# A change to a kernel

A Trainium2 kernel in raw Bass. Each change is traced through the code before it is run; then its result is given, and at the end why.

## The inputs

From the reference program:

~~~python
kernel_name = 'mk_flamingo_gated_d1_seqx_r8_f94d82'
~~~

The reference program's inputs, by name, type and shape:

~~~text
x: float32 [64, 128, 128]
ctx_1024: float32 [64, 77, 128]
g_xattn: float32 [1]
g_ffn: float32 [1]
L0_xattn_Wk: float32 [128, 128]
L0_xattn_Wq: float32 [128, 128]
L0_xattn_Wv: float32 [128, 128]
L0_ffn_sim_matrix: float32 [128, 16]
L0_ffn_gates: float32 [16]
L0_ffn_q_proj: float32 [16, 128, 128]
L0_ffn_k_proj: float32 [16, 128, 128]
L0_ffn_v_proj: float32 [16, 128, 128]
L0_ffn_o_proj: float32 [16, 128, 128]
~~~

## The kernel

This version passes the check below. Parts that the changes do not touch are left out, as marked.

~~~python
from contextlib import ExitStack
import concourse.bass as bass
from concourse import mybir
ALU = mybir.AluOpType
ACT = mybir.ActivationFunctionType
F32 = mybir.dt.float32
F16 = mybir.dt.float16
U32 = mybir.dt.uint32
I32 = mybir.dt.int32
AX_X = mybir.AxisListType.X
P = 128
G = 4
Q, K, V, O = range(4)
EPS = 1e-5
X_UP = 4096.0
W_UP = 16384.0
W_SLOTS = 4
F_SLOTS = 4
Z_SLOTS = 8
G_SLOTS = 3
LEAD = 4
O_READY = 7
Y_FIRST = 8
X_HEAD = 3
P_HEAD = 2
S_PAD = 96
GATE_STEPS = 12
EXP_AT = 8
QUAD = 4
PAIRS_Y = 8
Y_PAIRS = ((0, 0, 2), (0, 2, 2), (1, 0, 0), (1, 2, 2), (2, 0, 2), (2, 2, 2), (3, 0, 2), (3, 2, 0))
Y_PAIRS_LAST = ((0, 0, 2), (0, 2, 0), (1, 0, 2), (1, 2, 0), (2, 0, 2), (2, 2, 1), (3, 0, 2), (3, 2, 2))
def flamingo_gated_moe_attention(nc, x, ctx_in, g_xattn, g_ffn, Wk, Wq, Wv, sim_matrix, gates,
                                 q_proj, k_proj, v_proj, o_proj, out):
    B, T, C = x.shape
    _, S, _ = ctx_in.shape
    E = sim_matrix.shape[1]
    assert T == P and C == P and E == 16 and B % G == 0
    NG = B // G
    N = G * P
    X_LOADS = [0, G, 2 * G, B // 4, B // 2, 3 * B // 4, B]
    RSQRT_C = float(P) ** -0.5
    PAIRS = E // 2
    with ExitStack() as ctx:
        def sb(name, shape, dt=F32):
            return ctx.enter_context(nc.sbuf_tensor(name, shape, dt))
        def psum(name):
            return ctx.enter_context(nc.psum_tensor(name, [P, N], F32))
        def sem(name):
            return ctx.enter_context(nc.semaphore(name))
        x_all = sb("x_all", [P, B, C])
        ctx_g = sb("ctx_g", [S, G, C])
        w_hi = sb("w_hi", [P, 4, E, P], F16)
        w_lo = sb("w_lo", [P, 4, E, P], F16)
        stage = sb("stage", [P, 4, E, P])
        zq = sb("zq", [P, 2, Z_SLOTS, N], F16)
        zq_full = sb("zq_full", [P, F_SLOTS, N])
        wq_bc = sb("wq_bc", [P, W_SLOTS, 2, N])
        ident = sb("ident", [P, P])
        ones = sb("ones", [P, P])
        iota_i = sb("iota_i", [P, E], I32)
        iota_f = sb("iota_f", [P, E])
        minus_half = sb("minus_half", [P, G])
        plus_half = sb("plus_half", [P, E])
        gx = sb("gx", [P, 1])
# ... lines 66 to 78 left out
        m_kq = sb("m_kq", [P, P])
        wvT = sb("wvT", [P, P])
        wmax = sb("wmax", [P, 4])
        wmax_t = sb("wmax_t", [4, 1])
        wmax_d = sb("wmax_d", [4, 4])
        wmax_all = sb("wmax_all", [P, 4])
        w_pow = sb("w_pow", [P, 4])
        w_up = sb("w_up", [P, 4])
        score_scale = sb("score_scale", [P, 1])
        out_scale = sb("out_scale", [P, 1])
        bn1 = sb("bn1", [P, G, 6])
        mv1 = sb("mv1", [P, G, 2])
        rstd1 = sb("rstd1", [P, G])
        shift1 = sb("shift1", [P, G])
        xn = sb("xn", [P, G, C])
        xnT = sb("xnT", [P, N])
        ctxT = sb("ctxT", [P, G * S])
        kxT = sb("kxT", [P, G * S])
        nmax_x = sb("nmax_x", [P, G])
        px = sb("px", [P, G, S_PAD])
        px_blk = sb("px_blk", [P, 3, G, 32])
        px_mix = sb("px_mix", [S, 4, G, 32])
        px_rows = nc.dram_tensor("px_rows", [4, 32, 3 * P], F32, kind="Internal").ap()
        sum_x = sb("sum_x", [P, G])
        rsum_x = sb("rsum_x", [P, G])
        pxT = sb("pxT", [S, N])
        vx = sb("vx", [S, N])
        bn2 = sb("bn2", [P, G, 6])
        mv2 = sb("mv2", [P, G, 2])
# ... lines 108 to 127 left out
        blk_rows = nc.dram_tensor("blk_rows", [3, 4, 32, N], F32, kind="Internal").ap()
# ... lines 129 to 133 left out
        w_rows = nc.dram_tensor("w_rows", [NG, E * G, P], F32, kind="Internal").ap()
        qT = sb("qT", [P, N])
        kT = sb("kT", [P, N])
        vT = sb("vT", [P, N])
        v_sb = sb("v_sb", [P, G, P])
        nmax_c = sb("nmax_c", [P, G])
        pc = sb("pc", [P, G, P])
        sum_c = sb("sum_c", [P, G])
        rsum_c = sb("rsum_c", [P, G])
        rs_d = sb("rs_d", [P, G])
        pcT = sb("pcT", [P, 4, G, 32])
        oT = sb("oT", [P, 2, 2, N], F16)
        y_sc = sb("y_sc", [P, 2, 2, QUAD, P])
        y_rest = sb("y_rest", [P, 2, P])
        acc = [psum("acc_q"), psum("acc_k"), psum("acc_v")]
        y0 = psum("y0")
        x2T_p = psum("x2T_p")
        oT_p = psum("oT_p")
        m0 = psum("m0")
        m1 = psum("m1")
        x_in = [sem(f"x_in{c}") for c in range(len(X_LOADS) - 1)]
        ctx_loaded = sem("ctx_loaded")
        kq_in = sem("kq_in")
        small_in = sem("small_in")
        proj_in = [sem(f"proj_in{m}") for m in range(4)]
        out_stored = sem("out_stored")
        pool_set = sem("pool_set")
        consts = sem("consts")
        tanh_done = sem("tanh_done")
        m_kq_done = sem("m_kq_done")
        wvT_done = sem("wvT_done")
        prep_pe = sem("prep_pe")
        prep_dve = sem("prep_dve")
        sn_step = sem("sn_step")
        share_step = sem("share_step")
# ... lines 169 to 182 left out
        ctxT_ps = sem("ctxT_ps")
        ctxT_sb = sem("ctxT_sb")
        kxT_ps = sem("kxT_ps")
# ... lines 186 to 198 left out
        x1_done = sem("x1_done")
# ... lines 200 to 230 left out
        cexp_done = sem("cexp_done")
# ... lines 232 to 246 left out
        def wait(eng, s, count):
            if count > 0:
                eng.wait_ge(s, count)
        def cap(groups):
            return min(groups, NG)
        def has(g):
            return 0 <= g < NG
        def passes(body):
            for i in range(NG + 2):
                body(i)
        def zq_at(i, s):
            g, e = (i, s + LEAD) if s < E - LEAD else (i + 1, s - E + LEAD)
            return [(g, e)] if has(g) else []
        END_Y_BANKS = ((y0, oT_p), (m0, m1), (acc[Q], acc[K]), (acc[V], x2T_p))
        def end_fill(g, p):
            return g == NG - 2 and p >= PAIRS_Y // 2
        def y_banks(g, p):
            if g == NG - 1:
                return END_Y_BANKS[p % 4]
            return END_Y_BANKS[2 + p % 2] if end_fill(g, p) else END_Y_BANKS[0]
        def y_pairs(g):
            return Y_PAIRS_LAST if g == NG - 1 else Y_PAIRS
        def y_at(i, s):
            if s % 2 == 1 or i >= NG:
                return []
            g, p = (i - 1, (s - Y_FIRST) // 2) if s >= Y_FIRST else (i - 2, (s + E - Y_FIRST) // 2)
            return [(g, p)] if has(g) else []
        def on_dve(g, p):
            return y_pairs(g)[p][2] > 0
        def added(g, p):
            return QUAD * (12 * g + sum(pair[2] for pair in y_pairs(g)[:p]))
        def scaled(g, p):
            return 4 * g + sum(2 - pair[2] for pair in y_pairs(g)[:p])
        def wait_y_read(eng, g, p):
            if y_pairs(g)[p][2] > 0:
                wait(eng, y_added, added(g, p + 1))
            if y_pairs(g)[p][2] < 2:
                wait(eng, y_scaled, scaled(g, p + 1))
        def wait_y_summed(eng, g, p):
            b = y_pairs(g)[p][1]
            same = [n for n in range(p) if y_pairs(g)[n][1] == b and (g < NG - 1 or on_dve(g, n))]
            if not same:
                wait(eng, x1_done, g + 1)
            elif on_dve(g, same[-1]):
                wait(eng, y_added, added(g, same[-1] + 1))
            else:
                wait(eng, y_pool_added, QUAD * scaled(g, same[-1] + 1))
        def wait_zq_low(eng, g, e):
            wait(eng, zq_lo_pool, E * g + e + 1)
        def wait_used(eng, g, e, used, last):
            if e == E - 1:
                wait(eng, last, g + 1)
            else:
                wait(eng, used, (E - 1) * g + e + 1)
        def before(g, e, slots):
            return (g, e - slots) if e >= slots else (g - 1, E + e - slots)
        def rows(t, g, b):
            return t[:, bass.ds(G * g + b, 1), :].rearrange("p a c -> p (a c)")
        def tok(b):
            return slice(b * P, (b + 1) * P)
        MAX_AT, SHARE_AT = (0, 2), ((0, 4), (0, 6))
        HIGH_AT = (0, 9)
        LOW_AT = (0, 11)
        @block.sync
        def _(sp):
            x_v = x.rearrange("b n c -> n b c")
            c_v = ctx_in.rearrange("b s c -> s b c")
            o_v = out.rearrange("b n c -> n b c")
            def load_x(c):
                seqs = slice(X_LOADS[c], X_LOADS[c + 1])
                sp.dma_start(x_all[:, seqs, :], x_v[:, seqs, :]).then_inc(x_in[c], 16)
            load_x(0)
            sp.dma_start(ctx_g[:], c_v[:, 0:G, :]).then_inc(ctx_loaded, 16)
            sp.dma_start(wq_sb[:], Wq).then_inc(kq_in, 16)
            sp.dma_start(wk_sb[:], Wk).then_inc(kq_in, 16)
            def load_weights(m, w):
                sp.dma_start(stage[:, m], w.rearrange("e c h -> c e h")).then_inc(proj_in[m], 16)
            def load_context(g):
                sp.wait_ge(ctxT_ps, g)
                sp.dma_start(ctx_g[:], c_v[:, bass.ds(G * g, G), :]).then_inc(ctx_loaded, 16)
            def blocks_out(n, src, done):
                sp.dma_start(blk_rows[n].rearrange("i t r -> (i t) r"),
                             src[:].rearrange("p j b n -> p (j b n)")).then_inc(done, 16)
            def blocks_in(n, dst, done):
                for j in range(4):
                    sp.dma_start(dst[32 * j:32 * (j + 1)].rearrange("t i b n -> t i (b n)"),
                                 blk_rows[n, :, :, P * j:P * (j + 1)].rearrange("i t r -> t i r")).then_inc(done, 16)
            def weight_rows(g):
                wait(sp, w_blk_done, g + 1)
                for i in range(4):
                    sp.dma_start(w_rows[g, :, 32 * i:32 * (i + 1)].rearrange("(k c) t -> c k t", k=2),
                                 w_blk[32 * i:32 * (i + 1)]).then_inc(w_rows_in, 16)
                wait(sp, w_rows_in, 64 * (g + 1))
            def spread(g, j, ring, done, full_done):
                wait(sp, full_done, E * g + 2 * (j - W_SLOTS + 1))
                src = w_rows[bass.ds(g, 1), 2 * G * j:2 * G * (j + 1), :].rearrange("a r n -> (a r n)")
                sp.dma_start(ring[:, j % W_SLOTS].rearrange("p e n -> p (e n)"),
                             src.partition_broadcast(P)).then_inc(done[j % W_SLOTS], 16)
            def spread_q(g, j):
                if has(g):
                    spread(g, j, wq_bc, wq_in, zq_full_done)
            def store(g):
                wait(sp, y_added, added(g + 1, 0))
                wait(sp, y_pool_added, QUAD * scaled(g + 1, 0))
                sp.dma_start(o_v[:, bass.ds(G * g, G), :], x_all[:, bass.ds(G * g, G), :]).then_inc(out_stored, 16)
            def store_last():
                wait(sp, y_added, added(NG - 1, PAIRS_Y - 1))
                sp.dma_start(o_v[:, B - 4:B - 2, :], x_all[:, B - 4:B - 2, :]).then_inc(out_stored, 16)
                wait(sp, y_added, added(NG - 1, PAIRS_Y) + 1)
                sp.dma_start(o_v[:, B - 2:B, :], x_all[:, B - 2:B, :]).then_inc(out_stored, 16)
            def head():
                sp.wait_ge(kq_in, 16 * 2)
                load_weights(Q, q_proj)
                load_context(1)
                load_weights(K, k_proj)
                load_weights(V, v_proj)
                load_x(1)
                load_weights(O, o_proj)
                load_x(2)
                load_context(2)
                weight_rows(0)
                for j in range(W_SLOTS):
                    spread_q(0, j)
                for j in (4, 5):
                    spread_q(0, j)
            def body(i):
                g1, g2, gc, gd = i + 2, i + 1, i - 1, i - 2
                for s in range(E):
# ... lines 375 to 412 left out
                        n = g1 - P_HEAD
                        wait(sp, px_blk_done, n + 1)
                        wait(sp, px_mix_in, 48 * n)
                        sp.dma_start(px_rows.rearrange("i t r -> (i t) r"),
                                     px_blk[:].rearrange("p j b n -> p (j b n)")).then_inc(px_blk_out, 16)
                        wait(sp, px_blk_out, 16 * (n + 1))
                        wait(sp, pxT_sb, g1)
                        for j in range(3):
                            keys = min(32, S - 32 * j)
                            sp.dma_start(px_mix[32 * j:32 * j + keys].rearrange("t i b n -> t i (b n)"),
                                         px_rows[:, 0:keys, P * j:P * (j + 1)].rearrange("i t r -> t i r")
                                         ).then_inc(px_mix_in, 16)
                    if s == 14:
                        spread_q(g2, 4)
                    if s == 15:
                        spread_q(g2, 5)
            head()
            passes(body)
            store_last()
            sp.wait_ge(out_stored, 16 * (NG + 1))
        @block.gpsimd
        def _(pool):
            nc.gpsimd.memset(ident[:], 0.0).then_inc(pool_set, 1)
            nc.gpsimd.memset(ones[:], 1.0)
            nc.gpsimd.memset(px[:], 0.0).then_inc(pool_set, 1)
            nc.gpsimd.memset(y_rest[:], 0.0)
            nc.gpsimd.memset(wmax[:], 0.0)
            nc.gpsimd.memset(minus_half[:], -0.5)
            nc.gpsimd.memset(plus_half[:], 0.5)
            nc.gpsimd.iota(iota_i[:], pattern=[[1, E]], base=0, channel_multiplier=0).then_inc(pool_set, 1)
            pool.wait_ge(pool_set, 3)
            nc.gpsimd.affine_select(out=ident[:], in_=ident[:], compare_op=ALU.not_equal, fill=1.0, base=0,
                                    pattern=[[-1, P]], channel_multiplier=1).then_inc(consts, 1)
            def setup_norms():
                pool.wait_ge(prep_dve, 3)
                nc.gpsimd.tensor_tensor(sim_nrm[:], sim_sq[:], plus_half[:], ALU.pow).then_inc(nrm_root, 1)
            def first_rstd(g):
                wait(pool, bn1_done, 2 * g + 2)
                wait(pool, xn_done, g)
                nc.gpsimd.tensor_scalar(shift1[:], mv1[:, :, 0], -1.0, None, ALU.mult)
                nc.gpsimd.tensor_scalar(rstd1[:], mv1[:, :, 1], EPS, None, ALU.add).then_inc(rstd1_step, 1)
                wait(pool, rstd1_step, 3 * g + 1)
                nc.gpsimd.tensor_tensor(rstd1[:], rstd1[:], minus_half[:], ALU.pow).then_inc(rstd1_step, 1)
                wait(pool, rstd1_step, 3 * g + 2)
                nc.gpsimd.tensor_tensor(shift1[:], shift1[:], rstd1[:], ALU.mult).then_inc(rstd1_step, 1)
            def second_rstd(g):
                wait(pool, bn2_done, 2 * g + 2)
                wait(pool, x2_done, g)
                nc.gpsimd.tensor_scalar(shift2[:], mv2[:, :, 0], -1.0, None, ALU.mult)
                nc.gpsimd.tensor_scalar(rstd2[:], mv2[:, :, 1], EPS, None, ALU.add).then_inc(rstd2_step, 1)
                wait(pool, rstd2_step, 3 * g + 1)
                nc.gpsimd.tensor_tensor(rstd2[:], rstd2[:], minus_half[:], ALU.pow).then_inc(rstd2_step, 1)
                wait(pool, rstd2_step, 3 * g + 2)
                nc.gpsimd.tensor_tensor(shift2[:], shift2[:], rstd2[:], ALU.mult).then_inc(rstd2_step, 1)
            def second_norm(g):
                wait(pool, rnorm_done, g)
                nc.gpsimd.tensor_scalar(norm2[:], mv2[:, :, 1], float(C), None, ALU.mult).then_inc(norm_step, 1)
                wait(pool, norm_step, 3 * g + 1)
                nc.gpsimd.tensor_tensor(norm2[:], norm2[:], plus_half[:, 0:G], ALU.pow).then_inc(norm_step, 1)
                wait(pool, norm_step, 3 * g + 2)
                nc.gpsimd.tensor_tensor(norm2[:], norm2[:], rstd2[:], ALU.mult).then_inc(norm_step, 1)
            def zq_low(g, e):
                wait(pool, zq_hi_done, E * g + e + 1)
                nc.gpsimd.tensor_tensor(zq[:, 1, e % Z_SLOTS, :], zq_full[:, e % F_SLOTS, :],
                                        zq[:, 0, e % Z_SLOTS, :], ALU.subtract).then_inc(zq_lo_pool, 1)
            def y_pool_add(g, p):
                _, b0, first = y_pairs(g)[p]
                n = scaled(g, p)
                wait(pool, y_scaled, scaled(g, p + 1))
                if g < NG - 1:
                    wait_y_summed(pool, g, p)
                done = QUAD * n
                for j in range(QUAD):
                    for b in range(first, 2):
                        wait(pool, y_pool_added, done - (1 - first))
                        total = rows(x_all, g, b0 + b) if g < NG - 1 else y_rest[:, b, :]
                        nc.gpsimd.tensor_tensor(total, y_sc[:, n // 2 % 2, b, j, :], total,
                                                ALU.add).then_inc(y_pool_added, 1)
                        done += 1
            def head():
                first_rstd(0)
                setup_norms()
                second_rstd(0)
                second_norm(0)
                first_rstd(1)
                for e in range(LEAD - 1):
                    zq_low(0, e)
                second_rstd(1)
                zq_low(0, LEAD - 1)
                first_rstd(2)
# ... lines 503 to 524 left out
        def _(act):
# ... lines 526 to 530 left out
            def constants():
                act.wait_ge(small_in, 16 * 5)
                nc.scalar.activation(sig[:], gates_b[:], ACT.Sigmoid)
                nc.scalar.activation(tanh_x[:], gx[:], ACT.Tanh)
                nc.scalar.activation(tanh_f[:], gf[:], ACT.Tanh).then_inc(tanh_done, 1)
                act.wait_ge(tanh_done, 1)
                act.wait_ge(prep_pe, 2)
                nc.scalar.activation(wvT[:], acc[K][:, 0:P], ACT.Copy, scale=tanh_x[:]).then_inc(wvT_done, 1)
                nc.scalar.activation(exp_0[:], tanh_f[:], ACT.Exp)
            def weight_high(m):
                act.wait_ge(scales_done, 1 if m < O else 2)
                nc.scalar.activation(w_hi[:, m], stage[:, m], ACT.Copy,
                                     scale=w_up[:, m:m + 1]).then_inc(hi_done[m], 1)
            def zq_high(g, e):
                wait(act, zq_full_done, E * g + e + 1)
                wait_used(act, *before(g, e, Z_SLOTS), zq_used, acc_ps[V])
                nc.scalar.activation(zq[:, 0, e % Z_SLOTS, :], zq_full[:, e % F_SLOTS, :],
                                     ACT.Copy).then_inc(zq_hi_done, 1)
            def y_scale(g, p, banks=(1, 0)):
                k, b0, _ = y_pairs(g)[p]
                n = scaled(g, p)
                wait(act, w_out_done, 2 * g + 2)
                wait(act, y_ps, PAIRS_Y * g + p + 1)
                wait(act, y_pool_added, QUAD * (n - 2))
                for b in banks:
                    bank = y_banks(g, p)[b]
# ... lines 557 to 561 left out
            def x2_norm(g):
                wait(act, rstd2_step, 3 * g + 3)
                wait(act, x2T_ps, g)
                for b in range(G):
                    last = nc.scalar.activation(x2[:, b, :], rows(x_all, g, b), ACT.Identity,
                                                bias=shift2[:, b:b + 1], scale=rstd2[:, b:b + 1])
                last.then_inc(x2_done, 1)
            def x2T_out(g):
                wait(act, x2T_ps, g + 1)
                wait(act, x2T_moved, g)
                wait(act, logit_ps, g)
                nc.scalar.activation(x2T[:], m0[:], ACT.Copy, scale=X_UP).then_inc(x2T_sb, 1)
            def x_norm(g):
                wait(act, rstd1_step, 3 * g + 3)
                if g <= X_HEAD:
                    wait(act, xnT_ps, g)
                else:
                    wait(act, xn_blk_done, g - X_HEAD)
                for b in range(G):
                    last = nc.scalar.activation(xn[:, b, :], rows(x_all, g, b), ACT.Identity,
                                                bias=shift1[:, b:b + 1], scale=rstd1[:, b:b + 1])
                last.then_inc(xn_done, 1)
            def xnT_out(g):
                wait(act, xscore_ps, g)
                if g < X_HEAD:
                    wait(act, xnT_ps, g + 1)
                    nc.scalar.activation(xnT[:], (acc[Q] if g == 1 else m0)[:], ACT.Copy).then_inc(xnT_sb, 1)
                else:
                    wait(act, xn_mix_in, 64 * (g - X_HEAD + 1))
                    nc.scalar.activation(xnT[:].rearrange("p (b i n) -> p b i n", b=G, n=32),
                                         xn_mix[:].rearrange("p i b n -> p b i n"), ACT.Copy).then_inc(xnT_sb, 1)
            def gate_exps(g):
                wait(act, gate_arg_done, g + 1)
                nc.scalar.activation(gate_e[:], gate_arg[:], ACT.Exp).then_inc(gate_exp, 1)
            def ctxT_out(g):
                wait(act, ctxT_ps, g + 1)
                wait(act, vx_ps, g)
                nc.scalar.activation(ctxT[:], m1[:, 0:G * S], ACT.Copy).then_inc(ctxT_sb, 1)
            def kxT_out(g):
                wait(act, kxT_ps, g + 1)
                wait(act, xscore_ps, g)
                nc.scalar.activation(kxT[:], m1[:, 0:G * S], ACT.Copy, scale=RSQRT_C).then_inc(kxT_sb, 1)
            def x_exps(g):
                wait(act, xmax_done, g + 1)
                if g <= P_HEAD:
                    wait(act, pxT_ps, g)
                else:
                    wait(act, px_blk_done, g - P_HEAD)
                wait(act, rsum_x_done, g)
                for b in range(G):
                    last = nc.scalar.activation(px[:, b, 0:S], m1[:, b * S:(b + 1) * S], ACT.Exp,
                                                bias=nmax_x[:, b:b + 1],
                                                accum_out=sum_x[:, b:b + 1])
                last.then_inc(xexp_done, 1)
            def vx_out(g):
                wait(act, vx_ps, g + 1)
                wait(act, att_ps, g)
                nc.scalar.activation(vx[:], m0[0:S, :], ACT.Copy).then_inc(vx_sb, 1)
            def x2T_move(g):
                wait(act, x2T_sb, g + 1)
                wait(act, zq_full_done, E * g)
                nc.scalar.activation(x2T_p[:], x2T[:], ACT.Copy).then_inc(x2T_moved, 1)
            def pxT_out(g):
                wait(act, att_ps, g)
                if g < P_HEAD:
                    wait(act, pxT_ps, g + 1)
                    nc.scalar.activation(pxT[:], m1[0:S, :], ACT.Copy).then_inc(pxT_sb, 1)
                else:
                    wait(act, px_mix_in, 48 * (g - P_HEAD + 1))
                    nc.scalar.activation(pxT[:].rearrange("p (b i n) -> p b i n", b=G, n=32),
                                         px_mix[:].rearrange("p i b n -> p b i n"), ACT.Copy).then_inc(pxT_sb, 1)
            def head():
                ctxT_out(0)
                act.wait_ge(prep_pe, 1)
                nc.scalar.activation(m_kq[:], acc[Q][:, 0:P], ACT.Copy).then_inc(m_kq_done, 1)
                x_norm(0)
                kxT_out(0)
                xnT_out(0)
                constants()
                x_exps(0)
                vx_out(0)
                pxT_out(0)
                x2_norm(0)
                x2T_out(0)
                weight_high(Q)
                ctxT_out(1)
                x_norm(1)
                gate_exps(0)
                kxT_out(1)
                xnT_out(1)
                x2T_move(0)
                weight_high(K)
                x_exps(1)
                vx_out(1)
                pxT_out(1)
                weight_high(V)
                for e in range(LEAD):
                    zq_high(0, e)
# ... lines 660 to 739 left out
        def _(dve):
            def stats(g, src, bn, mv, done):
                for b in range(G):
                    last = nc.vector.bn_stats(bn[:, b, :], rows(src, g, b))
                last.then_inc(done, 1)
                wait(dve, done, 2 * g + 1)
                for b in range(G):
                    last = nc.vector.bn_aggr(mv[:, b, :], bn[:, b, :])
                last.then_inc(done, 1)
            def setup():
                dve.wait_ge(small_in, 16 * 5)
                nc.vector.tensor_tensor(sim_sq[:], sim_sb[:], sim_sb[:], ALU.mult).then_inc(prep_dve, 1)
                dve.wait_ge(consts, 1)
                nc.vector.tensor_copy(iota_f[:], iota_i[:]).then_inc(prep_dve, 1)
                dve.wait_ge(prep_pe, 3)
                nc.vector.tensor_copy(sim_sq[:], acc[V][:, 0:E]).then_inc(prep_dve, 1)
            def weight_max(m):
                dve.wait_ge(proj_in[m], 16)
                nc.vector.tensor_reduce(wmax[:, m:m + 1], stage[:, m].rearrange("p e h -> p (e h)"), AX_X,
                                        ALU.max, apply_absolute_value=True).then_inc(wmax_done, 1)
            def setup_gate():
                dve.wait_ge(nrm_root, 1)
                nc.vector.tensor_scalar(sim_nrm[:], sim_nrm[:], 1e-12, None, ALU.max).then_inc(sn_step, 1)
                dve.wait_ge(sn_step, 1)
                nc.vector.reciprocal(sim_nrm[:], sim_nrm[:]).then_inc(sn_step, 1)
                dve.wait_ge(sn_step, 2)
                nc.vector.tensor_tensor(sn[:], sim_sb[:], sim_nrm[:], ALU.mult).then_inc(prep_dve, 1)
            SHARE_BANKS = ((acc[V], acc[K]), (y0, oT_p))
            SHARE_STEPS = 6
            def share_largest(turn):
                dve.wait_ge(wmax_ps, 2 * turn + 1)
                nc.vector.tensor_reduce(wmax_t[:], SHARE_BANKS[turn][0][0:4, 0:P], AX_X,
                                        ALU.max).then_inc(share_step, 1)
                dve.wait_ge(share_step, SHARE_STEPS * turn + 1)
                nc.vector.tensor_scalar(wmax_d[:], ident[0:4, 0:4], wmax_t[:], None, ALU.mult).then_inc(share_step, 1)
# ... lines 775 to 796 left out
            def weight_low(m):
                dve.wait_ge(hi_done[m], 1)
                nc.vector.scalar_tensor_tensor(
                    out=w_lo[:, m].rearrange("p e h -> p (e h)"), in0=stage[:, m].rearrange("p e h -> p (e h)"),
                    scalar=w_up[:, m:m + 1], in1=w_hi[:, m].rearrange("p e h -> p (e h)"),
                    op0=ALU.mult, op1=ALU.subtract).then_inc(lo_done[m], 1)
            def blocks_transposed(dst, src, done):
                nc.vector.transpose(dst[:].rearrange("p j b n -> p b j n"),
                                    src.rearrange("p b (j n) -> p b j n", n=32)).then_inc(done, 1)
            def gate_logits(g):
                def link(ins, n):
                    ins.then_inc(gate_step, 1)
                    dve.wait_ge(gate_step, GATE_STEPS * g + n)
# ... lines 810 to 821 left out
                def link(ins, n):
                    ins.then_inc(gate_step, 1)
                    dve.wait_ge(gate_step, GATE_STEPS * g + n)
# ... lines 825 to 843 left out
                def link(ins, n):
                    ins.then_inc(gate_step, 1)
                    dve.wait_ge(gate_step, GATE_STEPS * g + n)
# ... lines 847 to 858 left out
            def zq_scale(g, e):
                if e == 0:
                    wait(dve, x2T_moved, g + 1)
                if e % 2 == 0:
                    j = e // 2
                    wait(dve, wq_in[j % W_SLOTS], 16 * (PAIRS // W_SLOTS * g + j // W_SLOTS + 1))
                wait_zq_low(dve, *before(g, e, F_SLOTS))
                nc.vector.tensor_tensor(zq_full[:, e % F_SLOTS, :], wq_bc[:, e // 2 % W_SLOTS, e % 2], x2T_p[:],
                                        ALU.mult).then_inc(zq_full_done, 1)
            def out_weights(g):
                dve.wait_ge(scales_done, 3)
                wait(dve, rsum_c_done, g + 1)
                nc.vector.tensor_scalar(rs_d[:], rsum_c[:], out_scale[:], None, ALU.mult).then_inc(w_out_done, 1)
                wait(dve, w_out_done, 2 * g + 1)
                wait(dve, y_added, added(g - 1, 0))
                wait(dve, y_scaled, scaled(g - 1, 0))
                nc.vector.tensor_tensor(w_out[:, g % 2], w_new[:, g % G_SLOTS],
                                        rs_d[:].unsqueeze(1).broadcast_to([P, E, G]), ALU.mult).then_inc(w_out_done, 1)
            def oT_low(g):
                wait(dve, oT_hi_done, g + 1)
                nc.vector.tensor_tensor(oT[:, g % 2, 1, :], oT_p[:], oT[:, g % 2, 0, :],
                                        ALU.subtract).then_inc(oT_lo_done, 1)
            def y_add(g, p):
                k, b0, _ = y_pairs(g)[p]
                n = added(g, p)
                banks = y_banks(g, p)[:y_pairs(g)[p][2]]
                wait(dve, w_out_done, 2 * g + 2)
                wait(dve, y_ps, PAIRS_Y * g + p + 1)
                wait_y_summed(dve, g, p)
                for j in range(QUAD):
                    for b, bank in enumerate(banks):
                        e = QUAD * k + j
                        wait(dve, y_added, n - len(banks) + 1)
                        nc.vector.scalar_tensor_tensor(
                            out=rows(x_all, g, b0 + b), in0=bank[:, tok(j)],
                            scalar=w_out[:, g % 2, e, b0 + b:b0 + b + 1], in1=rows(x_all, g, b0 + b),
                            op0=ALU.mult, op1=ALU.add).then_inc(y_added, 1)
                        n += 1
            def y_rest_add():
                wait(dve, y_pool_added, QUAD * scaled(NG - 1, PAIRS_Y))
                wait(dve, y_added, added(NG - 1, PAIRS_Y))
                nc.vector.tensor_tensor(x_all[:, B - 2:B, :], x_all[:, B - 2:B, :], y_rest[:],
                                        ALU.add).then_inc(y_added, 1)
            def first_stats(g):
                dve.wait_ge(x_in[max(c for c, first in enumerate(X_LOADS) if first <= g * G)], 16)
                wait(dve, rstd1_step, 3 * g)
                stats(g, x_all, bn1, mv1, bn1_done)
            def x2_norm_inverse(g):
                wait(dve, norm_step, 3 * g + 3)
                nc.vector.tensor_scalar(rnorm2[:], norm2[:], 1e-12, X_UP, ALU.max,
                                        ALU.mult).then_inc(rnorm_done, 1)
                wait(dve, rnorm_done, g + 1)
                nc.vector.reciprocal(rnorm2[:], rnorm2[:]).then_inc(rnorm_inv, 1)
            def x_max(g):
                wait(dve, xscore_ps, g + 1)
                wait(dve, xexp_done, g)
                nc.vector.tensor_reduce(nmax_x[:], m1[:, 0:G * S].rearrange("p (b t) -> p b t", b=G),
                                        AX_X, ALU.max, negate=True).then_inc(xmax_done, 1)
            def x_sum(g):
                wait(dve, xexp_done, g + 1)
                nc.vector.reciprocal(rsum_x[:], sum_x[:]).then_inc(rsum_x_done, 1)
            def x1_add(g):
                wait(dve, att_ps, g + 1)
                wait(dve, rsum_x_done, g + 1)
                for b in range(G):
                    last = nc.vector.scalar_tensor_tensor(
                        out=rows(x_all, g, b), in0=m1[:, tok(b)], scalar=rsum_x[:, b:b + 1],
                        in1=rows(x_all, g, b), op0=ALU.mult, op1=ALU.add)
                last.then_inc(x1_done, 1)
            def second_stats(g):
                wait(dve, x1_done, g + 1)
                wait(dve, rstd2_step, 3 * g)
                wait(dve, norm_step, 3 * g)
                stats(g, x_all, bn2, mv2, bn2_done)
            def head():
                first_stats(0)
                setup()
                x_max(0)
                weight_max(Q)
                x_sum(0)
                weight_max(K)
                x1_add(0)
                second_stats(0)
                weight_max(V)
                setup_gate()
                share_largest(0)
                first_stats(1)
                weight_scales(0)
                x2_norm_inverse(0)
                gate_logits(0)
                gate_mask(0)
                gate_softmax(0)
                weight_low(Q)
                x_max(1)
                weight_low(K)
                x_sum(1)
                zq_scale(0, 0)
                zq_scale(0, 1)
                weight_low(V)
                zq_scale(0, 2)
                x1_add(1)
                second_stats(1)
                zq_scale(0, 3)
                first_stats(2)
            def body(i):
                g1, g2, gc, gd = i + 2, i + 1, i - 1, i - 2
                for s in range(E):
                    for g, e in zq_at(i, s):
                        zq_scale(g, e)
                    if s == 11 and has(g1):
                        wait(dve, xexp_done, g1 + 1)
                        wait(dve, px_blk_out, 16 * (g1 - P_HEAD))
                        blocks_transposed(px_blk, px[:], px_blk_done)
                    for g, p in y_at(i, s - 1):
                        if on_dve(g, p):
                            y_add(g, p)
                    if s == 0 and 0 <= gc < NG - 1:
                        wait(dve, acc_sb[V], gc + 1)
                        wait(dve, v_blk_out, 16 * gc)
                        blocks_transposed(v_blk, vT[:].rearrange("p (b n) -> p b n", b=G), v_blk_done)
                    if s == 1 and X_HEAD <= g1 < NG:
                        wait(dve, xn_done, g1 + 1)
                        wait(dve, xn_blk_out, 16 * (g1 - X_HEAD))
                        blocks_transposed(xn_blk, xn[:], xn_blk_done)
                    if s == 1 and has(gc):
                        wait(dve, cscore_ps, gc + 1)
                        wait(dve, cexp_done, gc)
                        nc.vector.tensor_reduce(nmax_c[:], m1[:].rearrange("p (b t) -> p b t", b=G), AX_X,
                                                ALU.max, negate=True).then_inc(cmax_done, 1)
                        wait(dve, cmax_done, 2 * gc + 1)
                        nc.vector.tensor_scalar(nmax_c[:], nmax_c[:], score_scale[:], None,
                                                ALU.mult).then_inc(cmax_done, 1)
                    if s == 3 and has(gc):
                        wait(dve, cexp_done, gc + 1)
                        nc.vector.reciprocal(rsum_c[:], sum_c[:]).then_inc(rsum_c_done, 1)
                    if s == 3 and 0 <= gc < NG - 1:
                        wait(dve, cexp_done, gc + 1)
                        wait(dve, pc_blk_out, 16 * gc)
                        blocks_transposed(pc_blk, pc[:], pc_blk_done)
# ... lines 998 to 1040 left out
        def _(pe):
            def setup_queries():
                pe.wait_ge(kq_in, 16 * 2)
                nc.tensor.matmul(acc[Q][:, 0:P], wk_sb[:], wq_sb[:], start=True, stop=True).then_inc(prep_pe, 1)
            def setup_values():
                pe.wait_ge(small_in, 16 * 5)
                nc.tensor.transpose(acc[K][:, 0:P], wv_sb[:], ident[:]).then_inc(prep_pe, 1)
                pe.wait_ge(prep_dve, 1)
                nc.tensor.matmul(acc[V][:, 0:E], ones[:], sim_sq[:], start=True, stop=True).then_inc(prep_pe, 1)
            def gather_max(turn, bank):
                pe.wait_ge(wmax_done, 3 + turn)
                pe.wait_ge(prep_dve, 3)
                nc.tensor.transpose(bank[0:4, 0:P], wmax[:], ident[:]).then_inc(wmax_ps, 1)
            def spread_max(turn, bank):
                pe.wait_ge(share_step, 6 * turn + 2)
                pe.wait_ge(wvT_done, 1)
                nc.tensor.matmul(bank[:, 0:4], ones[0:4, :], wmax_d[:], start=True, stop=True).then_inc(wmax_ps, 1)
# ... lines 1058 to 1084 left out
            def y_chunk(g, k, b, bank, first=False):
                for n, (half, w) in enumerate(((0, w_hi), (0, w_lo), (1, w_hi))):
                    if first and n == 2:
                        pe.wait_ge(oT_lo_done, g + 1)
                    last = nc.tensor.matmul(bank[:], oT[:, g % 2, half, tok(b)],
                                            w[:, O, QUAD * k:QUAD * (k + 1), :].rearrange("p e c -> p (e c)"),
                                            start=(n == 0), stop=(n == 2))
                return last
# ... lines 1093 to 1119 left out
            SMALL_AT = [(Q, 1), (K, 0), (K, 2), (V, 1)]
# ... lines 1121 to 1137 left out
            def scores(g, i):
                wait(pe, acc_sb[K], g + 1)
                wait(pe, x1_done, cap(i + 2))
                for b in range(G):
                    done = nc.tensor.matmul(m1[:, tok(b)], qT[:, tok(b)], kT[:, tok(b)], start=True, stop=True)
                done.then_inc(cscore_ps, 1)
            def x2_transpose(g):
                wait(pe, x2_done, g + 1)
                wait(pe, vx_sb, g + 1)
                for b in range(G):
                    last = nc.tensor.transpose(m0[:, tok(b)], x2[:, b, :], ident[:])
                last.then_inc(x2T_ps, 1)
            def xn_transpose(g):
                wait(pe, xn_done, g + 1)
                wait(pe, logit_read, cap(g))
                for b in range(G):
                    last = nc.tensor.transpose((acc[Q] if g == 1 else m0)[:, tok(b)], xn[:, b, :], ident[:])
                last.then_inc(xnT_ps, 1)
            def ctx_transpose(g):
                wait(pe, ctx_loaded, 16 * g + 16)
                wait(pe, cexp_done, cap(g - 2))
                wait(pe, x1_done, cap(g))
                for b in range(G):
                    last = nc.tensor.transpose(m1[:, b * S:(b + 1) * S], ctx_g[:, b, :],
                                               ident[0:S, 0:S])
                last.then_inc(ctxT_ps, 1)
            def kx_product(g):
                wait(pe, ctxT_sb, g + 1)
                nc.tensor.matmul(m1[:, 0:G * S], m_kq[:], ctxT[:], start=True, stop=True).then_inc(kxT_ps, 1)
            def vx_product(g):
                wait(pe, logit_read, cap(g))
                wait(pe, xnT_sb, g + 1)
                for b in range(G):
                    last = nc.tensor.matmul(m0[0:S, tok(b)], ctxT[:, b * S:(b + 1) * S], wvT[:],
                                            start=True, stop=True)
                last.then_inc(vx_ps, 1)
            def px_transpose(g):
                wait(pe, xexp_done, g + 1)
                for b in range(G):
                    last = nc.tensor.transpose(m1[0:S, tok(b)], px[:, b, 0:S], ident[:])
                last.then_inc(pxT_ps, 1)
            def att_product(g):
                wait(pe, pxT_sb, g + 1)
                wait(pe, vx_sb, g + 1)
                for b in range(G):
                    last = nc.tensor.matmul(m1[:, tok(b)], pxT[:, tok(b)], vx[:, tok(b)],
                                            start=True, stop=True)
                last.then_inc(att_ps, 1)
            def head():
                pe.wait_ge(consts, 1)
                ctx_transpose(0)
                setup_queries()
                setup_values()
                pe.wait_ge(m_kq_done, 1)
                kx_product(0)
                xn_transpose(0)
                for b in range(G):
                    small_product(-2, 9, b)
                pe.wait_ge(wvT_done, 1)
                vx_product(0)
                px_transpose(0)
                att_product(0)
                gather_max(0, acc[V])
                x2_transpose(0)
                spread_max(0, acc[K])
                pe.wait_ge(prep_dve, 4)
                for b in range(G):
                    small_product(-1, 4, b)
                ctx_transpose(1)
                kx_product(1)
                xn_transpose(1)
                for b in range(G):
                    small_product(-1, 9, b)
                vx_product(1)
                px_transpose(1)
                att_product(1)
            def body(i):
                g1, g2, gc, gd = i + 2, i + 1, i - 1, i - 2
                for s in range(E):
# ... lines 1217 to 1223 left out
                    if s == 0 and end:
                        wait(pe, acc_sb[V], gc + 1)
                        wait(pe, vx_sb, cap(i + 2))
                        for b in range(G):
                            done = nc.tensor.transpose(m0[:, tok(b)], vT[:, tok(b)], ident[:])
                        done.then_inc(v_tok_ps, 1)
                    if end and s < 2:
                        y_pair(gd, PAIRS_Y // 2 + s)
                    if s == 1 and has(gc) and not end:
                        scores(gc, i)
                    if s == 2 and has(g2):
                        x2_transpose(g2)
                    if s == 4 and end:
                        wait(pe, cexp_done, gc + 1)
                        for b in range(G):
                            last = nc.tensor.transpose(m1[:, tok(b)], pc[:, b, :], ident[:])
                        last.then_inc(cpT_ps, 1)
                    if s == 5 and g1 < X_HEAD:
                        xn_transpose(g1)
                    if s == 6 and has(g1):
                        ctx_transpose(g1)
                    if s == 7 and has(g1):
                        kx_product(g1)
                    if s == O_READY and has(gc):
                        wait(pe, v_tok_sb, gc + 1)
                        if end:
                            wait(pe, cpT_sb, 1)
                        else:
                            wait(pe, cpT_in, 64 * (gc + 1))
                        if end:
                            wait_y_read(pe, gd, 3)
                        elif gc > 0:
# ... lines 1256 to 1277 left out
_INS = ['x', 'ctx_1024', 'g_xattn', 'g_ffn', 'L0_xattn_Wk', 'L0_xattn_Wq', 'L0_xattn_Wv', 'L0_ffn_sim_matrix',
        'L0_ffn_gates', 'L0_ffn_q_proj', 'L0_ffn_k_proj', 'L0_ffn_v_proj', 'L0_ffn_o_proj']
def kernel(**inputs):
# ... lines 1281 to 1286 left out
    for name in _INS:
        a = _np.ascontiguousarray(inputs[name])
        arrays[f"in_{name}_dram"] = a
        args.append(nc.dram_tensor(f"in_{name}_dram", a.shape, _mybir.dt.from_np(a.dtype), kind="ExternalInput").ap())
    out = nc.dram_tensor("out_dram", arrays["in_x_dram"].shape, _mybir.dt.float32, kind="ExternalOutput").ap()
# ... lines 1292 to 1295 left out
~~~

## The check

Each version is built for the chip and then run in the instruction-level simulator with its race detector on. The run must end, and the outputs must be finite and agree with the reference within bounds. A version can fail by a data race, a semaphore race, a deadlock, NaN or inf, wrong values, a read of memory that it has not written, or a refusal by the build. The simulator fills memory that was never written with NaN and refuses most reads of bytes that still belong to an earlier tile.

## Change 1, to the kernel above

~~~diff
--- before.py
+++ after.py
@@ -24,6 +24,7 @@
 X_HEAD = 3
 P_HEAD = 2
 S_PAD = 96
+C_HEAD = 3
 GATE_STEPS = 12
 EXP_AT = 8
 QUAD = 4
@@ -50,6 +51,10 @@
             return ctx.enter_context(nc.semaphore(name))
         x_all = sb("x_all", [P, B, C])
         ctx_g = sb("ctx_g", [S, G, C])
+        ctx_t = sb("ctx_t", [S_PAD, G, C])
+        ctx_blk = sb("ctx_blk", [S_PAD, 4, G, 32])
+        ctx_mix = sb("ctx_mix", [P, 3, G, 32])
+        ctx_rows = nc.dram_tensor("ctx_rows", [3, 32, N], F32, kind="Internal").ap()
         w_hi = sb("w_hi", [P, 4, E, P], F16)
         w_lo = sb("w_lo", [P, 4, E, P], F16)
         stage = sb("stage", [P, 4, E, P])
@@ -92,7 +97,7 @@
         shift1 = sb("shift1", [P, G])
         xn = sb("xn", [P, G, C])
         xnT = sb("xnT", [P, N])
-        ctxT = sb("ctxT", [P, G * S])
+        ctxT = sb("ctxT", [P, G, S_PAD])
         kxT = sb("kxT", [P, G * S])
         nmax_x = sb("nmax_x", [P, G])
         px = sb("px", [P, G, S_PAD])
@@ -143,7 +148,7 @@
         rs_d = sb("rs_d", [P, G])
         pcT = sb("pcT", [P, 4, G, 32])
         oT = sb("oT", [P, 2, 2, N], F16)
-        y_sc = sb("y_sc", [P, 2, 2, QUAD, P])
+        y_sc = stage[:, Q].rearrange("p (n b j) c -> p n b j c", n=2, b=2)
         y_rest = sb("y_rest", [P, 2, P])
         acc = [psum("acc_q"), psum("acc_k"), psum("acc_v")]
         y0 = psum("y0")
@@ -153,6 +158,10 @@
         m1 = psum("m1")
         x_in = [sem(f"x_in{c}") for c in range(len(X_LOADS) - 1)]
         ctx_loaded = sem("ctx_loaded")
+        ctx_t_in = sem("ctx_t_in")
+        ctx_blk_done = sem("ctx_blk_done")
+        ctx_blk_out = sem("ctx_blk_out")
+        ctx_mix_in = sem("ctx_mix_in")
         kq_in = sem("kq_in")
         small_in = sem("small_in")
         proj_in = [sem(f"proj_in{m}") for m in range(4)]
@@ -322,8 +331,14 @@
             def load_weights(m, w):
                 sp.dma_start(stage[:, m], w.rearrange("e c h -> c e h")).then_inc(proj_in[m], 16)
             def load_context(g):
-                sp.wait_ge(ctxT_ps, g)
-                sp.dma_start(ctx_g[:], c_v[:, bass.ds(G * g, G), :]).then_inc(ctx_loaded, 16)
+                if g < C_HEAD:
+                    sp.wait_ge(ctxT_ps, g)
+                    dst, done = ctx_g, ctx_loaded
+                else:
+                    sp.wait_ge(pool_set, 4)
+                    wait(sp, ctx_blk_done, g - C_HEAD)
+                    dst, done = ctx_t, ctx_t_in
+                sp.dma_start(dst[0:S], c_v[:, bass.ds(G * g, G), :]).then_inc(done, 16)
             def blocks_out(n, src, done):
                 sp.dma_start(blk_rows[n].rearrange("i t r -> (i t) r"),
                              src[:].rearrange("p j b n -> p (j b n)")).then_inc(done, 16)
@@ -422,10 +437,23 @@
                             sp.dma_start(px_mix[32 * j:32 * j + keys].rearrange("t i b n -> t i (b n)"),
                                          px_rows[:, 0:keys, P * j:P * (j + 1)].rearrange("i t r -> t i r")
                                          ).then_inc(px_mix_in, 16)
+                    if s == 13 and C_HEAD <= g1 + 1 < NG:
+                        n = g1 + 1 - C_HEAD
+                        wait(sp, ctx_blk_done, n + 1)
+                        wait(sp, ctx_mix_in, 64 * n)
+                        sp.dma_start(ctx_rows.rearrange("i t r -> (i t) r"),
+                                     ctx_blk[:].rearrange("p j b n -> p (j b n)")).then_inc(ctx_blk_out, 16)
                     if s == 14:
                         spread_q(g2, 4)
                     if s == 15:
                         spread_q(g2, 5)
+                    if s == 15 and C_HEAD <= g1 + 1 < NG:
+                        wait(sp, ctx_blk_out, 16 * (g1 + 2 - C_HEAD))
+                        wait(sp, ctxT_sb, g1 + 1)
+                        for j in range(4):
+                            sp.dma_start(ctx_mix[32 * j:32 * (j + 1)].rearrange("t i b n -> t i (b n)"),
+                                         ctx_rows[:, :, P * j:P * (j + 1)].rearrange("i t r -> t i r")
+                                         ).then_inc(ctx_mix_in, 16)
             head()
             passes(body)
             store_last()
@@ -435,12 +463,13 @@
             nc.gpsimd.memset(ident[:], 0.0).then_inc(pool_set, 1)
             nc.gpsimd.memset(ones[:], 1.0)
             nc.gpsimd.memset(px[:], 0.0).then_inc(pool_set, 1)
+            nc.gpsimd.memset(ctx_t[:], 0.0).then_inc(pool_set, 1)
             nc.gpsimd.memset(y_rest[:], 0.0)
             nc.gpsimd.memset(wmax[:], 0.0)
             nc.gpsimd.memset(minus_half[:], -0.5)
             nc.gpsimd.memset(plus_half[:], 0.5)
             nc.gpsimd.iota(iota_i[:], pattern=[[1, E]], base=0, channel_multiplier=0).then_inc(pool_set, 1)
-            pool.wait_ge(pool_set, 3)
+            pool.wait_ge(pool_set, 4)
             nc.gpsimd.affine_select(out=ident[:], in_=ident[:], compare_op=ALU.not_equal, fill=1.0, base=0,
                                     pattern=[[-1, P]], channel_multiplier=1).then_inc(consts, 1)
             def setup_norms():
@@ -594,9 +623,15 @@
                 wait(act, gate_arg_done, g + 1)
                 nc.scalar.activation(gate_e[:], gate_arg[:], ACT.Exp).then_inc(gate_exp, 1)
             def ctxT_out(g):
-                wait(act, ctxT_ps, g + 1)
                 wait(act, vx_ps, g)
-                nc.scalar.activation(ctxT[:], m1[:, 0:G * S], ACT.Copy).then_inc(ctxT_sb, 1)
+                if g < C_HEAD:
+                    wait(act, ctxT_ps, g + 1)
+                    nc.scalar.activation(ctxT[:, :, 0:S], m1[:, 0:G * S].rearrange("p (b t) -> p b t", b=G),
+                                         ACT.Copy).then_inc(ctxT_sb, 1)
+                else:
+                    wait(act, ctx_mix_in, 64 * (g - C_HEAD + 1))
+                    nc.scalar.activation(ctxT[:].rearrange("p b (i n) -> p b i n", n=32),
+                                         ctx_mix[:].rearrange("p i b n -> p b i n"), ACT.Copy).then_inc(ctxT_sb, 1)
             def kxT_out(g):
                 wait(act, kxT_ps, g + 1)
                 wait(act, xscore_ps, g)
@@ -969,6 +1004,10 @@
                         wait(dve, xexp_done, g1 + 1)
                         wait(dve, px_blk_out, 16 * (g1 - P_HEAD))
                         blocks_transposed(px_blk, px[:], px_blk_done)
+                    if s == 12 and C_HEAD <= g1 + 1 < NG:
+                        wait(dve, ctx_t_in, 16 * (g1 + 2 - C_HEAD))
+                        wait(dve, ctx_blk_out, 16 * (g1 + 1 - C_HEAD))
+                        blocks_transposed(ctx_blk, ctx_t[:], ctx_blk_done)
                     for g, p in y_at(i, s - 1):
                         if on_dve(g, p):
                             y_add(g, p)
@@ -1163,12 +1202,15 @@
                 last.then_inc(ctxT_ps, 1)
             def kx_product(g):
                 wait(pe, ctxT_sb, g + 1)
-                nc.tensor.matmul(m1[:, 0:G * S], m_kq[:], ctxT[:], start=True, stop=True).then_inc(kxT_ps, 1)
+                if g >= C_HEAD:
+                    wait(pe, cexp_done, cap(g - 2))
+                    wait(pe, x1_done, cap(g))
+                nc.tensor.matmul(m1[:, 0:G * S], m_kq[:], ctxT[:, :, 0:S], start=True, stop=True).then_inc(kxT_ps, 1)
             def vx_product(g):
                 wait(pe, logit_read, cap(g))
                 wait(pe, xnT_sb, g + 1)
                 for b in range(G):
-                    last = nc.tensor.matmul(m0[0:S, tok(b)], ctxT[:, b * S:(b + 1) * S], wvT[:],
+                    last = nc.tensor.matmul(m0[0:S, tok(b)], ctxT[:, b, 0:S], wvT[:],
                                             start=True, stop=True)
                 last.then_inc(vx_ps, 1)
             def px_transpose(g):
@@ -1240,7 +1282,7 @@
                         last.then_inc(cpT_ps, 1)
                     if s == 5 and g1 < X_HEAD:
                         xn_transpose(g1)
-                    if s == 6 and has(g1):
+                    if s == 6 and g1 < C_HEAD:
                         ctx_transpose(g1)
                     if s == 7 and has(g1):
                         kx_product(g1)
~~~

### Trace

**Step 1. Hunks in order.**
- `C_HEAD = 3`: groups 0 to 2 keep the TensorE context transpose; later ones leave it.
- New SBUF `ctx_t`, `ctx_blk`, `ctx_mix`; new DRAM `ctx_rows` [3, 32, 512].
- `ctxT` goes from [P, G*S] to [P, G, 96].
- `y_sc` becomes a view of `stage[:, Q]`.
- Four semaphores: `ctx_t_in`, `ctx_blk_done`, `ctx_blk_out`, `ctx_mix_in`.
- `load_context`: from g = 3 it fills `ctx_t`, behind `pool_set` and `ctx_blk_done`.
- SP gains a store at s = 13 and four loads at s = 15.
- Pool gains a memset of `ctx_t`; its `pool_set` wait becomes 4.
- `ctxT_out` gets two branches; DVE gets a transpose at s = 12.
- `kx_product` takes two waits and a 3-D moving operand; `vx_product` slices the new layout; `ctx_transpose` is limited to g1 < 3.

**Step 2. Space.** Per partition: `ctx_t` 4·128·4 = 2048 bytes, `ctx_blk` 4·4·32·4 = 2048, `ctx_mix` 3·4·32·4 = 1536, `ctxT` adds 16·(96 − S). The old `y_sc` took 2·2·4·128·4 = 8192. `px_mix` slices of `min(32, S - 32 * j)` for j = 2 imply S > 64, so `ctxT` adds under 512 bytes. The total shrinks.

**Step 3. The `y_sc` view.** `stage[:, Q]` is [P, 16, 128] in F32. Splitting 16 as (n=2, b=2, j) gives j = 4 = QUAD, so the shape and dtype of `y_sc` are unchanged, and `y_sc[:, n // 2 % 2, b, j, :]` in `y_pool_add` still indexes it.

**Step 4. Does `y_scale` overwrite `stage[:, Q]` while it is still needed?** Printed readers are `weight_max(Q)`, `weight_high(Q)` and `weight_low(Q)`. `weight_high(Q)` is on ACT itself, in the head, and raises `hi_done[Q]`, for which DVE's `weight_low(Q)` waits. The two DVE readers stand in DVE's head. `y_scale(0, p)` has `wait(act, w_out_done, 2 * g + 2)`, that is 2. The second `out_weights(0)` instruction raises it on the same FIFO DVE, after `weight_low(Q)` and behind a self-wait. The value chain agrees: y for group 0 derives from queries that need `w_lo[Q]`, guarded by `lo_done[Q]`. The load into `stage[:, Q]` ended before `weight_max(Q)` by `proj_in[Q]`. No printed line reloads it. Whether an unprinted declaration also aliases `stage[:, Q]` cannot be read.

**Step 5. `pool_set`.** Increments: ident memset, px memset, ctx_t memset, iota: four. Pool waits for 4 and SP waits for 4, so every increment is required and no subset can satisfy them. The affine select on `ident` still follows the ident memset.

**Step 6. Context load.** The head calls `load_context(1)` and `(2)`, both under C_HEAD, with waits `ctxT_ps` 1 and 2, reachable from PE's head. With group 0, `ctx_loaded` reaches 48, which is what `ctx_transpose(2)` asks (16·2+16). PE calls it at i = 0, s = 6 since g1 = 2 < 3. For g = 3 the load waits `pool_set` 4, then writes rows 0:S of `ctx_t`; rows S to 95 keep memset zeros. For g = 5 it waits `ctx_blk_done` 2, so the transpose of group 4 has read the buffer. The calls in the body are in left-out lines. The previous wait `ctxT_ps >= g` for g = g1+1 is met at PE s = 6, so that call fits the second half of the pass, but its exact s is unseen.

**Step 7. DVE at s = 12.** i = 0: g1+1 = 3, waits `ctx_t_in` 16·(4−3) = 16 and `ctx_blk_out` 0. i = 1: 32 and 16. Last trip g1+1 = NG−1: 16·(NG−3) and 16·(NG−4). Each load therefore precedes its read, and each store precedes the overwrite of `ctx_blk`. Only one load is in flight on `ctx_t_in`, since load n waits for block n−1. The transpose covers 96 partitions and 128 channels per sequence, all multiples of 32, in SBUF.

**Step 8. Do the indices recompose the transpose?** Block transpose: `ctx_blk[32i+c, j, b, t]` = ctx(token 32i+t, b, channel 32j+c). `ctx_rows[i, c, 128j+32b+t]` holds it; 4·4·32 = 512 = N. The load for j takes columns 128j to 128j+127 as `t i r`, giving `ctx_mix[32j+c, i, b, t]`, destination [32, 3, 128], source [32, 3, 128]. `ctxT_out` views ctxT as p b i n and the source as p b i n, so `ctxT[ch, b, 32i+t]` is right. Partition moves go through dim 0 of the SBUF side only, with separate DMAs per j, as the Trainium skill's DMA page requires.

**Step 9. SP hazards.** With n = g1+1−3: s = 13 waits `ctx_blk_done` n+1 and `ctx_mix_in` 64n, so the prior four reads of `ctx_rows` landed. s = 15 waits `ctx_blk_out` 16·(n+1), which closes the read after write through DRAM by full completion count. It also waits `ctxT_sb` g1+1, so `ctxT_out(g1)` has read `ctx_mix`. `ctxT_out(3)` waits 64, `ctxT_out(4)` 128: always all four DMAs, and the next four are issued only after a wait for the former total. No mixed increments can satisfy an early wait.

**Step 10. Cycle?** SP s = 13 of pass 0 needs DVE s = 12. DVE before it needs zq_scale(1, 0), whose spread for slot 0 was not moved by the diff, plus the context load. `spread_q(g2, 4)` at s = 14 needs zq_full 16·g2+2, reached at DVE s = 13, which does not need SP s = 14. SP s = 15 needs `ctxT_out(g1)` of this pass; that waits for loads from the previous pass's s = 15. `ctxT_out(3)` in pass 1 needs only pass 0. The chain goes backward in passes. It would close only if the unseen load came after s = 13, which the lines do not suggest.

**Step 11. Waits removed with `ctx_transpose`.** It carried `ctx_loaded`, `cexp_done` cap(g−2), `x1_done` cap(g). The latter two protect m1; `kx_product` now holds both for g ≥ 3 before its first write of m1. In pass i = 1, g = 3: `cexp_done` 1 is group 0's, gc = 0, and `x1_done` 3 is group 2's, from the pass before; both are reachable. ACT no longer reads m1 in `ctxT_out`, and `kxT_out` still waits `kxT_ps`.

**Step 12. ctxT readers.** `wait(act, vx_ps, g)` orders the overwrite after `vx_product(g−1)`, and `kx_product(g−1)` stands before it on PE, whose matmuls complete in order. Columns S to 95 are unwritten for g < 3, but both readers take 0:S.

**Step 13. Operands.** `ctxT[:, :, 0:S]` streams G·S ≤ 384 elements into m1[:, 0:G*S], within one bank, in b-then-t order. The counts match; dimensions differ (3-D against 2-D). The Trainium skill does not say that a builder rejects this, and the hardware operand has room for the steps. `ctxT[:, b, 0:S]` is [128, S] stationary, output m0[0:S]. The ACT copy for g < 3 uses matching [P, G, S] views.

**Step 14. Weighing.** Nothing printed fails. The riskiest new access is `y_sc` over `stage[:, Q]`, closed by `wait(act, w_out_done, 2 * g + 2)`; next the `ctx_rows` round trip, closed by `wait(sp, ctx_blk_out, 16 * (g1 + 2 - C_HEAD))`. Remaining doubt lies in the unseen load position, a hidden alias, and the 3-D matmul operand. The forecast is a pass.

Verdict before the run: it passes the check (chance of passing: 81 in 100).

### Result

The version passed the check. It also gave the right result on a Trainium2 chip.

## Why change 1 passed

A near version failed with a data race:

~~~text
RaceCondition: Serialization hazard (Pool instruction with Q7 core 4 writing SBUF partitions 64-79 then Pool instruction with Q7 core 0 writing SBUF partitions 64-79): the earlier instruction is Pool instruction #14 and engine Pool is only synchronized with Pool instructions through #13 when the current instruction issues; two Q7 cores both reading, or both writing, the same 16 SBUF partitions at the same time can corrupt data and hang the Pool engine (seen on trn2 hardware). Make the Pool engine wait for the earlier instruction's completion before it issues the current one.
Earlier instruction:
[cut]
~~~

From that version to this one:

~~~diff
--- before.py
+++ after.py
@@ -159,4 +159,5 @@
         x_in = [sem(f"x_in{c}") for c in range(len(X_LOADS) - 1)]
         ctx_loaded = sem("ctx_loaded")
+        ctx_t_in = sem("ctx_t_in")
         ctx_blk_done = sem("ctx_blk_done")
         ctx_blk_out = sem("ctx_blk_out")
@@ -333,10 +334,10 @@
                 if g < C_HEAD:
                     sp.wait_ge(ctxT_ps, g)
-                    dst = ctx_g
+                    dst, done = ctx_g, ctx_loaded
                 else:
                     sp.wait_ge(pool_set, 4)
                     wait(sp, ctx_blk_done, g - C_HEAD)
-                    dst = ctx_t
-                sp.dma_start(dst[0:S], c_v[:, bass.ds(G * g, G), :]).then_inc(ctx_loaded, 16)
+                    dst, done = ctx_t, ctx_t_in
+                sp.dma_start(dst[0:S], c_v[:, bass.ds(G * g, G), :]).then_inc(done, 16)
             def blocks_out(n, src, done):
                 sp.dma_start(blk_rows[n].rearrange("i t r -> (i t) r"),
@@ -463,4 +464,5 @@
             nc.gpsimd.memset(ones[:], 1.0)
             nc.gpsimd.memset(px[:], 0.0).then_inc(pool_set, 1)
+            nc.gpsimd.memset(ctx_t[:], 0.0).then_inc(pool_set, 1)
             nc.gpsimd.memset(y_rest[:], 0.0)
             nc.gpsimd.memset(wmax[:], 0.0)
@@ -468,8 +470,7 @@
             nc.gpsimd.memset(plus_half[:], 0.5)
             nc.gpsimd.iota(iota_i[:], pattern=[[1, E]], base=0, channel_multiplier=0).then_inc(pool_set, 1)
-            pool.wait_ge(pool_set, 3)
+            pool.wait_ge(pool_set, 4)
             nc.gpsimd.affine_select(out=ident[:], in_=ident[:], compare_op=ALU.not_equal, fill=1.0, base=0,
                                     pattern=[[-1, P]], channel_multiplier=1).then_inc(consts, 1)
-            nc.gpsimd.memset(ctx_t[64:S_PAD], 0.0).then_inc(pool_set, 1)
             def setup_norms():
                 pool.wait_ge(prep_dve, 3)
@@ -1005,5 +1006,5 @@
                         blocks_transposed(px_blk, px[:], px_blk_done)
                     if s == 12 and C_HEAD <= g1 + 1 < NG:
-                        wait(dve, ctx_loaded, 16 * (g1 + 2))
+                        wait(dve, ctx_t_in, 16 * (g1 + 2 - C_HEAD))
                         wait(dve, ctx_blk_out, 16 * (g1 + 1 - C_HEAD))
                         blocks_transposed(ctx_blk, ctx_t[:], ctx_blk_done)
~~~

The place that breaks most easily is the zero fill of `ctx_t` on Pool. In the near version `memset(ctx_t[64:S_PAD], 0.0)` stood directly after the `affine_select` on `ident`, with no wait between them. `ident[:]` starts at partition 0, so its core 4 writes 64-79. `ctx_t[64:S_PAD]` starts at 64, and cores are counted from the operand's start, so its core 0 writes the same 64-79. That is the overlap in the message. Instruction #14 is the `affine_select`: `pool.wait_ge(pool_set, 3)` needs the increment of the `iota`, so it synchronized Pool with everything before the `affine_select`, which fits "only synchronized with Pool instructions through #13", and nothing else stands between that wait and the memset.

The passing line is `nc.gpsimd.memset(ctx_t[:], 0.0).then_inc(pool_set, 1)`. It starts at partition 0, so its cores 0 to 5 keep the same 16 partitions as in the neighbouring memsets, which also start at 0. It also moved in front of the wait, now for 4.

The rule (two Q7 cores must not write the same 16 partitions unordered) comes from the message. The Trainium skill's GPSIMD page adds that consecutive Pool instructions are no barrier between cores. The near version also shared `ctx_loaded` between both context buffers; whether that alone would fail is not run.

The trace in hindsight. The pass rests on steps 7 to 11, which order the `ctx_t`, `ctx_blk`, `ctx_rows` and `ctx_mix` round trip and restore the m1 waits in `kx_product`. Step 5 counts the four `pool_set` increments correctly but never asks which Q7 cores write which partitions, so it does not show why the new fill is safe from the near version's fault. Step 14 ranks `y_sc` and the DRAM trip as riskiest instead. Step 6 (where the later `load_context` calls stand), step 10 (which leans on that place) and step 4 (a hidden alias of `stage[:, Q]`) rest on left-out lines. The result settles the doubt about the 3-D operand `ctxT[:, :, 0:S]`: it builds and gives right values on the chip.

To carry over. When a change adds a Pool instruction, compare its operand's start partition with those of neighbouring Pool instructions: where the starts differ, different Q7 cores may touch the same 16 partitions, so a completion wait must stand between them.
